# A change to a kernel

A Trainium2 kernel in raw Bass. Each change is traced through the code before it is run; then its result is given, and at the end why.

## The inputs

From the reference program:

~~~python
kernel_name = 'mk_adaln_d2_jaxref_r8_4f6504'
~~~

The reference program's inputs, by name, type and shape:

~~~text
L0_attn_x: float32 [1, 2048, 256]
L0_attn_wq: float32 [256, 256]
L0_attn_wk: float32 [256, 256]
L0_attn_wv: float32 [256, 256]
L0_attn_wo: float32 [256, 256]
L0_ffn_W: float32 [256, 256]
L0_ffn_bias: float32 [256]
L0_ffn_rw1: float32 [64, 256]
L0_ffn_rb1: float32 [64]
L0_ffn_rw2: float32 [32, 64]
L0_ffn_rb2: float32 [32]
L0_ffn_A: float32 [16, 16, 256]
L0_ffn_B: float32 [16, 256, 16]
L0_ffn_gates: float32 [16]
L0_c: float32 [1, 256]
L0_wmod: float32 [256, 1536]
L1_attn_slope_rate: float32 [16, 1, 1]
L1_attn_Wqkv: float32 [6144, 256]
L1_attn_Wg: float32 [2048, 256]
L1_attn_norm_w: float32 [2048]
L1_attn_Wo: float32 [256, 2048]
L1_ffn_W_up: float32 [1024, 256]
L1_ffn_W_gate: float32 [1024, 256]
L1_ffn_W_down: float32 [256, 1024]
L1_c: float32 [1, 256]
L1_wmod: float32 [256, 1536]
~~~

## The kernel

This version passes the check below. Parts that the changes do not touch are left out, as marked.

~~~python
from contextlib import ExitStack
import concourse.bass as bass
from concourse import mybir
F32 = mybir.dt.float32
BF16 = mybir.dt.bfloat16
U32 = mybir.dt.uint32
ALU = mybir.AluOpType
ACT = mybir.ActivationFunctionType
AX = mybir.AxisListType
P = 128
S = 2048
D = 256
KD = D // P
TILES = S // P
GT = 4
GROUPS = TILES // GT
GN = GT * P
LN_EPS = 1e-5
H0, DK = 16, 16
HG = 4
HGROUPS = H0 // HG
VW = 32
Q_PART = (0, 0, 1, 1, 0, 2)
K_PART = (0, 1, 0, 1, 2, 0)
TERMS = len(Q_PART) * DK
RHID, EXPERTS = 64, 16
# ... lines 27 to 32 left out
class Stage:
    def __init__(self, nc, ctx, stage, *names):
        self.nc = nc
        self.made = {n: ctx.enter_context(nc.semaphore(f"{stage}_{n}")) for n in names}
    def __getitem__(self, name):
        return self.made[name]
    def clear(self):
        for s in self.made.values():
            self.nc.gpsimd.sem_clear(s)
        self.nc.all_engine_barrier()
class Chain:
    def __init__(self, eng, sem):
        self.eng, self.sem, self.n = eng, sem, 0
    def did(self, ins):
        ins.then_inc(self.sem, 1)
        self.n += 1
    def settle(self):
        self.eng.wait_ge(self.sem, self.n)
    def link(self, ins):
        self.did(ins)
        self.settle()
LN_SEMS = ("ln_stats", "ln_std", "ln_xn", "ln_tr", "ln_ha", "ln_hv", "vec")
class Norm:
    def __init__(self, nc, ctx, name, ident, eps, banks):
        sb = lambda n, s: ctx.enter_context(nc.sbuf_tensor(f"{name}_{n}", s, F32))
# ... lines 58 to 62 left out
        self.ident, self.eps, self.banks = ident, eps, banks
# ... lines 64 to 86 left out
    def modulate(self, nc, a, v, sem, hT, scale1, shift):
# ... lines 88 to 95 left out
def modulation(nc, ctx, bank, mods, gates, ins):
    with ExitStack() as c:
        sb = lambda n, s: c.enter_context(nc.sbuf_tensor(f"mod_{n}", s, F32))
# ... lines 99 to 105 left out
        sem = Stage(nc, c, "mod", "load", "silu", "rep", "cols", "rows", "vec")
        with nc.Block() as block:
            @block.sync
            def _(sp):
                for l in range(2):
                    sp.dma_start(cT[:, l, :], ins[f"c{l}"]).then_inc(sem["load"], 16)
                    sp.dma_start(wm[:, l], ins[f"wmod{l}"]).then_inc(sem["load"], 16)
            @block.scalar
            def _(a):
                a.wait_ge(sem["load"], 64)
                nc.scalar.activation(scT[:], cT[:], ACT.Silu).then_inc(sem["silu"], 1)
            @block.tensor
            def _(pe):
# ... lines 119 to 127 left out
                for l in range(2):
                    for n, at in enumerate((2 * D, 5 * D)):
# ... lines 130 to 132 left out
                last.then_inc(sem["rows"], 1)
            @block.vector
            def _(v):
                chain = Chain(v, sem["vec"])
                chain.link(nc.vector.memset(ones[:], 1.0))
# ... lines 138 to 148 left out
                v.wait_ge(sem["rows"], 1)
                for l in range(2):
                    g = bank[1 + l][:].rearrange("p (n d) -> p n d", n=2)
                    chain.link(nc.vector.tensor_copy(mag[:, l], g))
                    chain.link(nc.vector.scalar_tensor_tensor(mag[:, l], mag[:, l], -1.0, mag[:, l], ALU.mult, ALU.max))
# ... lines 154 to 158 left out
def rope_front(nc, bank, x, v_all, ident, eps, mods, parts_dram, ins):
    with ExitStack() as c:
        sb = lambda n, s, dt=F32: c.enter_context(nc.sbuf_tensor(f"rf_{n}", s, dt))
        norm = Norm(nc, c, "rf", ident, eps, bank[0:2])
        hT = sb("hT", [P, KD, GN])
        wqk = sb("wqk", [P, KD, 2 * D])
        wv = sb("wv", [P, KD, D])
        cos = sb("cos", [P, TILES, DK])
        sin = sb("sin", [P, TILES, DK])
        straight = sb("straight", [P, 2, 2 * D])
        crossed = sb("crossed", [P, 2, 2 * D])
        turned = sb("turned", [P, GT, 2 * D])
        part = sb("part", [P, 4, 3, GN], BF16)
        rest = sb("rest", [P, 4, GN])
        sem = Stage(nc, c, "rf", *LN_SEMS, "load", "qk", "v", "turned", "vcopy", "tr", "high", "rest", "parts",
                    "pool", "store")
        heads = 2 * D // DK
        pairs = lambda ap: ap.rearrange("p (h i two) -> p h i two", i=DK // 2, two=2)
        def table(t, g, n):
            row = t[:, bass.ds(g * GT + n, 1), :].rearrange("p one (i two) -> p one i two", two=2)
            return row.to_broadcast([P, heads, DK // 2, 2])
        with nc.Block() as block:
            @block.sync
            def _(sp):
                sp.dma_start(wqk[:], ins["wqk"]).then_inc(sem["load"], 16)
                sp.dma_start(wv[:], ins["wv"]).then_inc(sem["load"], 16)
                sp.dma_start(cos[:], ins["cos"]).then_inc(sem["load"], 16)
                sp.dma_start(sin[:], ins["sin"]).then_inc(sem["load"], 16)
                sp.wait_ge(sem["load"], 64)
        sem.clear()
        with nc.Fori(0, GROUPS) as g:
            with nc.Block() as block:
                @block.vector
                def _(v):
                    chain = Chain(v, sem["vec"])
                    norm.vector(nc, v, chain, sem, x[:, bass.ds(g * GT, GT), :])
                    norm.modulate(nc, None, v, sem, hT, mods[:, 0, 0, 1, :], mods[:, 0, 0, 0, :])
                    for t in range(GT):
# ... lines 197 to 199 left out
                        chain.link(nc.vector.tensor_tensor(pairs(crossed[:, t % 2, :]),
                                                           pairs(bank[2][:])[:, :, :, ::-1],
                                                           table(sin, g, t), ALU.mult))
                        nc.vector.tensor_tensor(turned[:, t, :], straight[:, t % 2, :], crossed[:, t % 2, :],
                                                ALU.add).then_inc(sem["turned"], 1)
                    for j in range(4):
                        v.wait_ge(sem["high"], j + 1)
                        nc.vector.tensor_tensor(rest[:, j, :], bank[4 + j][:], part[:, j, 0, :],
                                                ALU.subtract).then_inc(sem["rest"], 1)
                @block.scalar
                def _(a):
                    norm.scalar_std(nc, a, sem)
                    norm.modulate(nc, a, None, sem, hT, mods[:, 0, 0, 1, :], mods[:, 0, 0, 0, :])
                    for t in range(GT):
                        a.wait_ge(sem["v"], t + 1)
                        nc.scalar.copy(v_all[:, bass.ds(g * GT + t, 1), :],
                                       bank[3][:, 0:D].unsqueeze(1)).then_inc(sem["vcopy"], 1)
                    for j in range(4):
                        a.wait_ge(sem["tr"], j + 1)
                        nc.scalar.copy(part[:, j, 0, :], bank[4 + j][:]).then_inc(sem["high"], 1)
                @block.tensor
                def _(pe):
                    norm.tensor(nc, pe, sem)
                    pe.wait_ge(sem["ln_ha"], 1)
                    pe.wait_ge(sem["ln_hv"], 1)
                    for t in range(GT):
                        if t:
                            pe.wait_ge(sem["turned"], t)
                        for k in range(KD):
                            last = nc.tensor.matmul(bank[2][:], hT[:, k, t * P:(t + 1) * P], wqk[:, k, :],
                                                    start=(k == 0), stop=(k == KD - 1))
                        last.then_inc(sem["qk"], 1)
                        if t:
                            pe.wait_ge(sem["vcopy"], t)
                        for k in range(KD):
                            last = nc.tensor.matmul(bank[3][:, 0:D], hT[:, k, t * P:(t + 1) * P], wv[:, k, :],
                                                    start=(k == 0), stop=(k == KD - 1))
                        last.then_inc(sem["v"], 1)
                    pe.wait_ge(sem["turned"], GT)
                    for j in range(4):
                        for t in range(GT):
                            last = nc.tensor.transpose(bank[4 + j][:, t * P:(t + 1) * P],
                                                       turned[:, t, j * P:(j + 1) * P], ident[:])
                        last.then_inc(sem["tr"], 1)
                @block.gpsimd
                def _(gp):
                    chain = Chain(gp, sem["pool"])
                    for j in range(4):
                        gp.wait_ge(sem["rest"], j + 1)
                        chain.link(nc.gpsimd.tensor_copy(part[:, j, 1, :], rest[:, j, :]))
                        nc.gpsimd.tensor_tensor(part[:, j, 2, :], rest[:, j, :], part[:, j, 1, :],
                                                ALU.subtract).then_inc(sem["parts"], 1)
                @block.sync
                def _(sp):
                    for j in range(4):
                        sp.wait_ge(sem["parts"], j + 1)
                        half = (j % 2) * P
                        dst = parts_dram[j // 2, :, half:half + P, bass.ds(g * GN, GN)].rearrange("c p s -> p c s")
# ... lines 258 to 460 stand in the diff
        sb = lambda n, s, dt=F32: c.enter_context(nc.sbuf_tensor(f"ff_{n}", s, dt))
        norm = Norm(nc, c, "ff", ident, eps, bank[0:2])
        hT = sb("hT", [P, KD, GN])
        stage = sb("stage", [P, GT, D])
        aT = sb("aT", [P, KD, GN])
        wo = sb("wo", [P, KD, D])
        wbase = sb("wbase", [P, KD, 2 * D])
        wexp = sb("wexp", [P, KD, D])
        rw1 = sb("rw1", [P, KD, RHID])
        rw2 = sb("rw2", [RHID, EXPERTS])
        rb1 = sb("rb1", [RHID, 1])
        rows = sb("rows", [1, 2, EXPERTS])
        brow = sb("brow", [1, EXPERTS])
        bias = sb("bias", [1, D])
        ones = sb("ones", [1, P])
        iota = sb("iota", [P, EXPERTS])
        sig = sb("sig", [RHID, GN])
        r1 = sb("r1", [RHID, GN])
        logit = sb("logit", [P, GT, EXPERTS])
        top = sb("top", [P, GT, 8])
        topi = sb("topi", [P, GT, 8], U32)
        topf = sb("topf", [P, GT, 2])
        gap = sb("gap", [P, 2, GT])
        sm = sb("sm", [P, 2, GT])
        coef = sb("coef", [P, 2, GT, EXPERTS])
        wxa = sb("wxa", [P, GT, D])
        wxaT = sb("wxaT", [P, KD, GN])
        upd = sb("upd", [P, GT, D])
        sem = Stage(nc, c, "ff", *LN_SEMS, "load", "stage", "atr", "aT", "y", "x1", "h1", "sig", "r1", "logit",
                    "gap", "sm", "base", "wxa", "wtr", "wxaT", "out")
        loads = (("wo", wo), ("wbase", wbase), ("wexp", wexp), ("rw1", rw1), ("rw2", rw2), ("rb1", rb1),
                 ("rows", rows), ("bias", bias), ("iota", iota))
        with nc.Block() as block:
            @block.sync
            def _(sp):
                for name, dst in loads:
                    sp.dma_start(dst[:], ins[name]).then_inc(sem["load"], 16)
            @block.vector
            def _(v):
                nc.vector.memset(ones[:], 1.0)
                v.wait_ge(sem["load"], 16 * len(loads))
                nc.vector.tensor_tensor(brow[:], rows[:, 0, :], rows[:, 1, :], ALU.add)
        sem.clear()
        with nc.Fori(0, GROUPS) as g:
            with nc.Block() as block:
                @block.scalar
                def _(a):
                    nc.scalar.copy(stage[:], attn[:, bass.ds(g * GT, GT), :]).then_inc(sem["stage"], 1)
                    a.wait_ge(sem["atr"], 1)
                    for k in range(KD):
                        last = nc.scalar.copy(aT[:, k, :], bank[k][:])
                    last.then_inc(sem["aT"], 1)
                    norm.scalar_std(nc, a, sem)
                    norm.modulate(nc, a, None, sem, hT, mods[:, 0, 1, 1, :], mods[:, 0, 1, 0, :])
# ... lines 515 to 519 left out
                    for k in range(KD):
                        last = nc.scalar.copy(wxaT[:, k, :], bank[k][:])
                    last.then_inc(sem["wxaT"], 1)
                @block.tensor
                def _(pe):
                    pe.wait_ge(sem["stage"], 1)
                    for k in range(KD):
                        for t in range(GT):
                            last = nc.tensor.transpose(bank[k][:, t * P:(t + 1) * P],
                                                       stage[:, t, k * P:(k + 1) * P], ident[:])
# ... lines 530 to 536 left out
                    norm.tensor(nc, pe, sem)
# ... lines 538 to 558 left out
                    for k in range(KD):
                        for t in range(GT):
                            last = nc.tensor.transpose(bank[k][:, t * P:(t + 1) * P],
                                                       wxa[:, t, k * P:(k + 1) * P], ident[:])
# ... lines 563 to 570 left out
                def _(v):
                    chain = Chain(v, sem["vec"])
                    x4 = x[:, bass.ds(g * GT, GT), :]
# ... lines 574 to 578 left out
                    chain.link(nc.vector.tensor_tensor(x4, x4, upd[:], ALU.add))
                    norm.vector(nc, v, chain, sem, x4)
                    norm.modulate(nc, None, v, sem, hT, mods[:, 0, 1, 1, :], mods[:, 0, 1, 0, :])
# ... lines 582 to 586 left out
                    chain.link(nc.vector.tensor_copy(logit[:], lg))
# ... lines 588 to 593 left out
                    nc.vector.tensor_tensor(gap[:, 1, :], top[:, :, 1], top[:, :, 0],
                                            ALU.subtract).then_inc(sem["gap"], 1)
# ... lines 596 to 617 left out
def decay_front(nc, bank, x, hT, ident, eps, mods):
    with ExitStack() as c:
        norm = Norm(nc, c, "df", ident, eps, bank[0:2])
        sem = Stage(nc, c, "df", *LN_SEMS)
        with nc.Fori(0, GROUPS) as g:
            h = hT[:, :, bass.ds(g * GN, GN)]
            with nc.Block() as block:
                @block.vector
                def _(v):
                    norm.vector(nc, v, Chain(v, sem["vec"]), sem, x[:, bass.ds(g * GT, GT), :])
                    norm.modulate(nc, None, v, sem, h, mods[:, 1, 0, 1, :], mods[:, 1, 0, 0, :])
                @block.scalar
                def _(a):
                    norm.scalar_std(nc, a, sem)
                    norm.modulate(nc, a, None, sem, h, mods[:, 1, 0, 1, :], mods[:, 1, 0, 0, :])
                @block.tensor
                def _(pe):
                    norm.tensor(nc, pe, sem)
            sem.clear()
def decay_attention(nc, bank, x, hT, ident, mods, gates, ins):
    with ExitStack() as c:
        sb = lambda n, s, dt=F32: c.enter_context(nc.sbuf_tensor(f"da_{n}", s, dt))
# ... lines 640 to 643 left out
        steps = sb("steps", [P, 4, P])
# ... lines 645 to 654 left out
        state = sb("state", [P, TILES, D1])
# ... lines 656 to 664 left out
        sem = Stage(nc, c, "da", "load", "small", "sneg", "dec", "dmask", "vec", "pool", "act", "proj", "evac", "ktr", "ktok",
                    "qd", "dl", "st", "sc", "sm", "o", "oT", "sq", "og", "y", "yadd", "ss", "rstd")
        PROJ, KTR, SC, DL, OB, YB = bank[0:2], bank[2], bank[3], bank[4], bank[5], bank[6:8]
        with nc.Block() as block:
            @block.sync
            def _(sp):
                sp.dma_start(nw[:], ins["nw"]).then_inc(sem["load"], 16)
                sp.dma_start(slope[:], ins["slope"]).then_inc(sem["load"], 16)
                sp.dma_start(steps[:], ins["steps"]).then_inc(sem["load"], 16)
                sp.wait_ge(sem["load"], 48)
            @block.vector
            def _(ve):
                nc.vector.memset(yacc[:], 0.0)
                nc.vector.memset(state[:, 0, :], 0.0)
                nc.vector.memset(ones[:], 1.0)
                nc.vector.memset(reps[:], RMS_EPS)
            @block.gpsimd
            def _(gp):
                nc.gpsimd.memset(ssum[:], 0.0)
# ... lines 684 to 690 left out
        order = first + second + third + fourth
        nth = {item: i for i, item in enumerate(order)}
        column = {"q": 0, "k": 2, "g": 4}
        with nc.Fori(0, PAIRS) as pr:
            with nc.Block() as block:
                @block.sync
                def _(sp):
                    sp.dma_start(w[:], ins["wpair"][bass.ds(pr, 1)].rearrange("o p k n -> (o p) k n")).then_inc(sem["load"], 16)
                    sp.dma_start(wo[:], ins["wo1"][bass.ds(pr, 1)].rearrange("o p k n -> (o p) k n")).then_inc(sem["load"], 16)
                @block.scalar
                def _(a):
# ... lines 702 to 708 left out
                    def drain(items):
                        for item in items:
                            kind, h, j = item
                            i = nth[item]
                            if item == ("k", 1, 0):
                                a.wait_ge(sem["ktr"], GROUPS)
                                a.wait_ge(sem["sc"], GROUPS)
# ... lines 716 to 718 left out
                            src = PROJ[i % 2][:]
                            if kind == "v":
                                dst, f = v[:, j:j + 2, :].rearrange("p t n -> p (t n)"), ACT.Silu
                            else:
                                at = slice(j * GN, (j + 1) * GN)
                                dst = {"q": qT[:, h, at], "k": kT[:, at], "g": gT[:, at]}[kind]
                                f = ACT.Tanh if kind == "g" else ACT.Silu
                            nc.scalar.activation(dst, src, f, scale=0.5 if kind == "g" else 1.0).then_inc(sem["evac"], 1)
                    def outs(h):
                        for j in range(GROUPS):
# ... lines 729 to 733 left out
                            nc.scalar.copy(oT[:, n % 2, :], OB[:]).then_inc(sem["oT"], 1)
# ... lines 735 to 741 left out
                def _(pe):
                    pe.wait_ge(sem["load"], 32)
# ... lines 744 to 774 left out
                    def block_scores(h, j):
# ... lines 776 to 782 left out
                        last.then_inc(sem["sc"], 1)
                    def deltas(h, j):
                        n = h * GROUPS + j
                        pe.wait_ge(sem["ktok"], n + 1)
                        pe.wait_ge(sem["evac"], nth[("v", 0, TILES - 2)] + 1)
                        if n:
                            pe.wait_ge(sem["st"], h * (TILES - 1) + j * GT)
# ... lines 790 to 794 left out
                    def attend(h, j):
                        n = h * GROUPS + j
                        pe.wait_ge(sem["sm"], n + 1)
                        pe.wait_ge(sem["st"], h * (TILES - 1) + j * GT + GT - 1)
# ... lines 799 to 838 left out
                def _(gp):
                    chain = Chain(gp, sem["pool"])
                    nc.gpsimd.tensor_copy(small[:, :, 0], slope[:, bass.ds(pr * 2, 2)])
                    nc.gpsimd.tensor_copy(small[:, :, 1], nw[:, bass.ds(pr * 2, 2)]).then_inc(sem["small"], 1)
                    def decay_queries(h):
                        gp.wait_ge(sem["evac"], nth[("q", h, GROUPS - 1)] + 1)
                        gp.wait_ge(sem["dec"], 1)
                        if h:
                            gp.wait_ge(sem["o"], GROUPS)
# ... lines 848 to 851 left out
                    def squares(h):
                        for j in range(GROUPS):
                            n = h * GROUPS + j
                            gp.wait_ge(sem["oT"], n + 1)
                            if n:
                                gp.wait_ge(sem["sq"], n)
# ... lines 858 to 865 left out
                def _(ve):
                    chain = Chain(ve, sem["vec"])
# ... lines 868 to 881 left out
                    def states(h, j):
# ... lines 883 to 886 left out
                        for b in range(j * GT, min(j * GT + GT, TILES - 1)):
                            if b:
                                ve.wait_ge(sem["st"], h * (TILES - 1) + b)
# ... lines 890 to 892 left out
                    def mask_scores(h, j):
                        n = h * GROUPS + j
                        ve.wait_ge(sem["sc"], n + 1)
# ... lines 896 to 922 left out
        with nc.Block() as block:
            @block.tensor
            def _(pe):
                for t in range(TILES):
                    last = nc.tensor.matmul(bank[0][:, t:t + 1], ssum[:, t * P:(t + 1) * P], ones[:], start=True, stop=True)
                last.then_inc(sem["ss"], 1)
            @block.scalar
            def _(a):
                a.wait_ge(sem["ss"], 1)
                nc.scalar.activation(rms[:, 0, :], bank[0][:, 0:TILES], ACT.Sqrt, bias=reps[:],
                                     scale=1.0 / F1).then_inc(sem["rstd"], 1)
            @block.vector
            def _(ve):
                chain = Chain(ve, sem["vec"])
                ve.wait_ge(sem["rstd"], 1)
                chain.link(nc.vector.reciprocal(rms[:, 1, :], rms[:, 0, :]))
                for t in range(TILES):
                    chain.did(nc.vector.scalar_tensor_tensor(yacc[:, t, :], yacc[:, t, :], rms[:, 1, t:t + 1],
                                                             gates[:, 1, 0, :], ALU.mult, ALU.mult))
                chain.settle()
                nc.vector.tensor_tensor(x[:], x[:], yacc[:], ALU.add)
        sem.clear()
def ternary_ffn(nc, bank, x, ident, eps, mods, gates, ins, out):
    with ExitStack() as c:
        sb = lambda n, s, dt=F32: c.enter_context(nc.sbuf_tensor(f"tf_{n}", s, dt))
        norm = Norm(nc, c, "tf", ident, eps, bank[0:2])
# ... lines 949 to 959 left out
        sem = Stage(nc, c, "tf", *LN_SEMS, "load", "abs", "sum", "up", "gate", "silu", "hid", "down", "store", "xdone")
# ... lines 961 to 963 left out
        with nc.Block() as block:
            @block.sync
            def _(sp):
                for i, name in enumerate(("wup", "wgate", "wdown")):
                    sp.dma_start(raw[:, i, :], ins[name]).then_inc(sem["load"], 16)
            @block.vector
            def _(v):
                chain = Chain(v, sem["vec"])
                nc.vector.memset(ones[:], 1.0)
                v.wait_ge(sem["load"], 48)
                nc.vector.tensor_reduce(asum[:], raw[:], AX.X, ALU.add, apply_absolute_value=True).then_inc(sem["abs"], 1)
                v.wait_ge(sem["sum"], 1)
                chain.link(nc.vector.tensor_scalar(scale[:], bank[0][:, 0:3], 1.0 / (D * DE), 1e-8, ALU.mult, ALU.add))
                chain.did(nc.vector.tensor_scalar(half[:, 0, :], scale[:], 0.5, None, ALU.mult))
                chain.link(nc.vector.tensor_scalar(half[:, 1, :], scale[:], -0.5, None, ALU.mult))
                for i in range(3):
                    chain.did(nc.vector.tensor_scalar(low[:], raw[:, i, :], half[:, 1, i:i + 1], None, ALU.is_lt))
                    chain.settle()
                    chain.link(nc.vector.scalar_tensor_tensor(tern[:, i, :], raw[:, i, :], half[:, 0, i:i + 1], low[:],
                                                              ALU.is_gt, ALU.subtract))
            @block.tensor
            def _(pe):
                pe.wait_ge(sem["abs"], 1)
                nc.tensor.matmul(bank[0][:, 0:3], ones[:], asum[:], start=True, stop=True).then_inc(sem["sum"], 1)
# ... lines 988 to 1017 left out
                def _(a):
                    norm.scalar_std(nc, a, sem)
                    norm.modulate(nc, a, None, sem, hT, mods[:, 1, 1, 1, :], mods[:, 1, 1, 0, :])
                    for e in range(KE):
                        a.wait_ge(sem["up"], e + 1)
                        if e >= 2:
                            a.wait_ge(sem["hid"], e - 1)
                        nc.scalar.activation(act[:, e % 2, :], bank[2 + e % 2][:], ACT.Silu,
                                             scale=scale[:, 0:1]).then_inc(sem["silu"], 1)
                @block.vector
                def _(v):
                    chain = Chain(v, sem["vec"])
# ... lines 1030 to 1046 left out
                def _(sp):
                    sp.wait_ge(sem["xdone"], 1)
                    sp.dma_start(out[:, bass.ds(g * GT, GT), :], x[:, bass.ds(g * GT, GT), :]).then_inc(sem["store"], 16)
                    sp.wait_ge(sem["store"], 16)
# ... lines 1051 to 1053 left out
        self.whole = whole
# ... lines 1055 to 1057 left out
def build(nc, ins, out, upto=99):
    parts_dram = nc.dram_tensor("qk_parts", [2, 3, D, S], BF16, kind="Internal").ap()
    with ExitStack() as ctx:
        sb = lambda n, s, dt=F32: ctx.enter_context(nc.sbuf_tensor(n, s, dt))
        bank = Banks(ctx.enter_context(nc.psum_tensor("psum", [P, 8, 512], F32)))
        x = sb("x", [P, TILES, D])
        ident = sb("ident", [P, P])
# ... lines 1065 to 1067 left out
        sem = Stage(nc, ctx, "top", "load")
        with nc.Block() as block:
            @block.sync
            def _(sp):
                sp.dma_start(x[:], ins["x"]).then_inc(sem["load"], 16)
                sp.dma_start(ident[:], ins["ident"]).then_inc(sem["load"], 16)
                sp.wait_ge(sem["load"], 32)
            @block.vector
            def _(v):
                nc.vector.memset(eps[:], LN_EPS)
        modulation(nc, ctx, bank, mods, gates, ins)
        with ExitStack() as c0:
            attn = c0.enter_context(nc.sbuf_tensor("attn", [P, TILES, D], F32))
            with nc.sbuf_tensor("v_all", [P, TILES, D], F32) as v_all:
# ... lines 1082 to 1084 left out
        with nc.sbuf_tensor("hT1", [P, KD, S], F32) as hT:
# ... lines 1086 to 1128 left out
    last = np.zeros((P, P), np.float32)
# ... lines 1130 to 1136 left out
def kernel(**inputs):
# ... lines 1138 to 1142 left out
    ins = {k: nc.dram_tensor(f"in_{k}", a.shape, mybir.dt.from_np(a.dtype), kind="ExternalInput").ap()
# ... lines 1144 to 1148 left out
~~~

## The check

Each version is built for the chip and then run in the instruction-level simulator with its race detector on. The run must end, and the outputs must be finite and agree with the reference within bounds. A version can fail by a data race, a semaphore race, a deadlock, NaN or inf, wrong values, a read of memory that it has not written, or a refusal by the build. The simulator fills memory that was never written with NaN and refuses most reads of bytes that still belong to an earlier tile.

## Change 1, to the kernel above

~~~diff
--- before.py
+++ after.py
@@ -258,203 +258,253 @@
                         sp.dma_start(dst, part[:, j]).then_inc(sem["store"], 16)
                     sp.wait_ge(sem["store"], 64)
             sem.clear()
+def attention_order():
+    order = []
+    steps = [(gi, cq) for gi in range(2) for cq in range(GROUPS)]
+    coming = [(s, piece) for s, (_, cq) in enumerate(steps) for piece in pieces(cq)]
+    dve = pe = 0.0
+    ready = {}
+    def maximum():
+        nonlocal dve, pe
+        s, piece = coming.pop(0)
+        order.append(("max", s, piece))
+        pe += piece[4] / 2400
+        dve = max(dve, pe) + piece[4] / 960 + 0.07
+        if not coming or coming[0][0] != s:
+            ready[s] = dve + 4.0
+    shifted, to_turn = -1, None
+    for s, (gi, cq) in enumerate(steps):
+        for kb in range(GT * (cq + 1)):
+            while s not in ready or (coming and dve < pe + 1.0) or (shifted < s and pe < ready[s] and coming):
+                maximum()
+            for near in (s, s + 1):
+                if shifted < near and near in ready and (near == s or pe > ready[near]):
+                    order.append(("shift", near))
+                    shifted = near
+            order.append(("exp", s, kb))
+            pe += 3.4 * (GN - max(0, kb - GT * cq) * P) / 1000
+            if kb == 1 and to_turn is not None:
+                order.append(("turn", to_turn))
+        to_turn = s
+    return steps, order + [("turn", to_turn)]
+def pieces(cq):
+    return [(t * HG + h, h, t, p, GN if p < cq else P * (t + 1))
+            for t in range(GT) for h in range(HG) for p in range(cq + 1)]
 def rope_attention(nc, bank, v_all, attn, ident, parts_dram, ins):
+    steps, order = attention_order()
     with ExitStack() as c:
         sb = lambda n, s, dt=F32: c.enter_context(nc.sbuf_tensor(f"ra_{n}", s, dt))
-        kst = sb("kst", [P, HG, S], BF16)
-        qst = sb("qst", [P, HG, S], BF16)
-        vg = sb("vg", [P, TILES, HG, VW])
+        kst = sb("kst", [P, 2, HG, S], BF16)
+        qst = sb("qst", [P, 2, HG, S], BF16)
+        vg = sb("vg", [P, 2, TILES, HG, VW])
         prob = sb("prob", [P, 2, HG, GN])
         sums = sb("sums", [P, GN])
-        pm = sb("pm", [P, GT * HG, GROUPS])
-        negm = sb("negm", [P, 2, GT * HG])
+        pm = sb("pm", [P, 2, GT * HG, GROUPS])
+        negm = sb("negm", [P, len(steps), GT * HG])
         nrest = sb("nrest", [P, 2, GT * HG])
-        mp = sb("mp", [P, GT * HG, VW], BF16)
+        mp = sb("mp", [P, len(steps), GT * HG, VW], BF16)
         rec = sb("rec", [P, GT, HG])
         mask_f = sb("mask_f", [P, 2, P])
         mask = sb("mask", [P, 2, P], BF16)
         identb = sb("identb", [P, P], BF16)
-        sem = Stage(nc, c, "ra", "load", "ready", "vg", "pm", "red", "neg", "mp", "trm", "shift", "sc", "exp",
+        sem = Stage(nc, c, "ra", "load", "next", "vg", "pm", "red", "neg", "mp", "trm", "shift", "sc", "exp",
                     "av", "avs", "trn", "norm", "vec", "pool")
-        PM, ST, AV, TR = bank[0:2], (2, 4), bank[6], bank[7]
+        PM, ST, AV, TR = bank[0:3], bank[3:6], bank[6], bank[7]
         TRb = TR[:].bitcast(BF16)
-        def pieces(cq):
-            return [(t * HG + h, h, t, p, GN if p < cq else P * (t + 1))
-                    for t in range(GT) for h in range(HG) for p in range(cq + 1)]
-        first_piece = [sum(len(pieces(j)) for j in range(cq)) for cq in range(GROUPS + 1)]
-        first_block = [sum(GT * j + GT for j in range(cq)) for cq in range(GROUPS + 1)]
+        LOADS = 16 * 2 * len(Q_PART)
+        first_piece = [sum(len(pieces(cq)) for _, cq in steps[:s]) for s in range(len(steps) + 1)]
+        first_block = [sum(GT * (cq + 1) for _, cq in steps[:s]) for s in range(len(steps) + 1)]
+        def load_stacks(sp, gi, group, done):
+            for side, dst, parts in ((0, qst, Q_PART), (1, kst, K_PART)):
+                for j, which in enumerate(parts):
+                    src = parts_dram[side, which, bass.ds(group * (HG * DK), HG * DK), :]
+                    sp.dma_start(dst[j * DK:(j + 1) * DK, gi, :, :],
+                                 src.rearrange("(h r) s -> r h s", r=DK)).then_inc(done, 16)
         with nc.Block() as block:
             @block.sync
             def _(sp):
                 sp.dma_start(mask_f[:], ins["mask"]).then_inc(sem["load"], 16)
+                load_stacks(sp, 0, 0, sem["next"])
+                sp.wait_ge(sem["next"], LOADS)
             @block.vector
             def _(v):
-                nc.vector.memset(kst[TERMS:P, :, :], 1.0)
+                nc.vector.memset(kst[TERMS:P, 0], 1.0)
                 nc.vector.memset(mp[:], 0.0)
                 nc.vector.tensor_copy(identb[:], ident[:])
-                chain = Chain(v, sem["vec"])
-                chain.link(nc.vector.memset(vg[:], 0.0))
-                nc.vector.memset(vg[:, :, :, DK:DK + 1], 1.0)
                 v.wait_ge(sem["load"], 16)
                 nc.vector.tensor_copy(mask[:], mask_f[:])
+            @block.gpsimd
+            def _(gp):
+                nc.gpsimd.memset(kst[TERMS:P, 1], 1.0)
+                chain = Chain(gp, sem["pool"])
+                chain.link(nc.gpsimd.memset(vg[:], 0.0))
+                nc.gpsimd.memset(vg[:, :, :, :, DK:DK + 1], 1.0)
         sem.clear()
-        with nc.Fori(0, HGROUPS) as g:
+        with nc.Fori(0, HGROUPS // 2) as turn:
             with nc.Block() as block:
                 @block.sync
                 def _(sp):
-                    for side, dst, order in ((0, qst, Q_PART), (1, kst, K_PART)):
-                        for j, which in enumerate(order):
-                            src = parts_dram[side, which, bass.ds(g * (HG * DK), HG * DK), :]
-                            sp.dma_start(dst[j * DK:(j + 1) * DK, :, :],
-                                         src.rearrange("(h r) s -> r h s", r=DK)).then_inc(sem["load"], 16)
+                    load_stacks(sp, 1, turn * 2 + 1, sem["load"])
+                    sp.wait_ge(sem["av"], first_block[GROUPS])
+                    load_stacks(sp, 0, 2 - turn * 2, sem["next"])
+                    sp.wait_ge(sem["next"], LOADS)
                 @block.gpsimd
                 def _(gp):
                     chain = Chain(gp, sem["pool"])
-                    src = v_all[:, :, bass.ds(g * (HG * DK), HG * DK)].rearrange("p t (h d) -> p t h d", h=HG)
-                    nc.gpsimd.tensor_copy(vg[:, :, :, 0:DK], src).then_inc(sem["vg"], 1)
-                    for cq in range(GROUPS):
-                        gp.wait_ge(sem["neg"], cq + 1)
-                        if cq:
-                            gp.wait_ge(sem["trm"], cq)
-                        m = negm[:, cq % 2, :]
-                        r = nrest[:, cq % 2, :]
-                        chain.link(nc.gpsimd.tensor_copy(mp[:, :, 0], m))
-                        chain.link(nc.gpsimd.tensor_tensor(r, m, mp[:, :, 0], ALU.subtract))
-                        chain.link(nc.gpsimd.tensor_copy(mp[:, :, 1], r))
-                        nc.gpsimd.tensor_tensor(mp[:, :, 2], r, mp[:, :, 1], ALU.subtract).then_inc(sem["mp"], 1)
+                    for gi in range(2):
+                        src = v_all[:, :, bass.ds((turn * 2 + gi) * (HG * DK), HG * DK)]
+                        last = nc.gpsimd.tensor_copy(vg[:, gi, :, :, 0:DK],
+                                                     src.rearrange("p t (h d) -> p t h d", h=HG))
+                    last.then_inc(sem["vg"], 1)
+                    for s in range(len(steps)):
+                        gp.wait_ge(sem["neg"], s + 1)
+                        m, r, to = negm[:, s, :], nrest[:, s % 2, :], mp[:, s]
+                        chain.link(nc.gpsimd.tensor_copy(to[:, :, 0], m))
+                        chain.link(nc.gpsimd.tensor_tensor(r, m, to[:, :, 0], ALU.subtract))
+                        chain.link(nc.gpsimd.tensor_copy(to[:, :, 1], r))
+                        nc.gpsimd.tensor_tensor(to[:, :, 2], r, to[:, :, 1], ALU.subtract).then_inc(sem["mp"], 1)
                 @block.vector
                 def _(v):
                     chain = Chain(v, sem["vec"])
-                    def normalize(cq):
-                        v.wait_ge(sem["trn"], cq + 1)
+                    def normalize(s):
+                        gi, cq = steps[s]
+                        v.wait_ge(sem["trn"], s + 1)
                         tr = TR[:].rearrange("p (t h w) -> p t h w", t=GT, h=HG)
                         chain.link(nc.vector.reciprocal(rec[:], tr[:, :, :, DK]))
-                        dst = attn[:, cq * GT:(cq + 1) * GT, bass.ds(g * (HG * DK), HG * DK)]
+                        dst = attn[:, cq * GT:(cq + 1) * GT, bass.ds((turn * 2 + gi) * (HG * DK), HG * DK)]
                         nc.vector.tensor_tensor(dst.rearrange("p t (h d) -> p t h d", h=HG), tr[:, :, :, 0:DK],
                                                 rec[:].unsqueeze(3).to_broadcast([P, GT, HG, DK]),
                                                 ALU.mult).then_inc(sem["norm"], 1)
-                    for cq in range(GROUPS):
-                        todo = pieces(cq)
-                        for i, (row, h, t, p, w) in enumerate(todo):
-                            n = first_piece[cq] + i
+                    n, waiting = 0, None
+                    for entry in order:
+                        if entry[0] == "max":
+                            s, (row, h, t, p, w) = entry[1:]
                             v.wait_ge(sem["pm"], n + 1)
-                            nc.vector.tensor_reduce(pm[:, row, p:p + 1], PM[n % 2][:, 0:w], AX.X,
+                            nc.vector.tensor_reduce(pm[:, s % 2, row, p:p + 1], PM[n % 3][:, 0:w], AX.X,
                                                     ALU.max).then_inc(sem["red"], 1)
-                            if cq >= 2 and i == len(todo) // 2:
-                                normalize(cq - 2)
-                        v.wait_ge(sem["red"], first_piece[cq + 1])
-                        if cq >= 2:
-                            v.wait_ge(sem["mp"], cq - 1)
-                        nc.vector.tensor_reduce(negm[:, cq % 2, :], pm[:, :, 0:cq + 1], AX.X, ALU.max,
-                                                negate=True).then_inc(sem["neg"], 1)
-                    for cq in range(GROUPS - 2, GROUPS):
-                        normalize(cq)
+                            n += 1
+                            if n == first_piece[s + 1]:
+                                v.wait_ge(sem["red"], n)
+                                nc.vector.tensor_reduce(negm[:, s, :], pm[:, s % 2, :, 0:steps[s][1] + 1], AX.X,
+                                                        ALU.max, negate=True).then_inc(sem["neg"], 1)
+                            if waiting is not None and n >= waiting[1]:
+                                normalize(waiting[0])
+                                waiting = None
+                        if entry[0] == "turn":
+                            if waiting is not None:
+                                normalize(waiting[0])
+                            waiting = (entry[1], n + 3)
+                        if entry[0] == "shift" and waiting is not None:
+                            normalize(waiting[0])
+                            waiting = None
+                    normalize(waiting[0])
                 @block.scalar
                 def _(a):
+                    def take_sums(s):
+                        a.wait_ge(sem["av"], first_block[s + 1])
+                        if s:
+                            a.wait_ge(sem["trn"], s)
+                        nc.scalar.copy(sums[:], AV[:]).then_inc(sem["avs"], 1)
                     e = 0
-                    for cq in range(GROUPS):
-                        a.wait_ge(sem["trm"], cq + 1)
-                        for h in range(HG):
-                            last = nc.scalar.copy(qst[TERMS:P, h, cq * GN:(cq + 1) * GN],
-                                                  TRb[h * VW:(h + 1) * VW, 0:GN])
-                        last.then_inc(sem["shift"], 1)
-                        for kb in range(GT * (cq + 1)):
+                    for entry in order:
+                        if entry[0] == "shift":
+                            s = entry[1]
+                            gi, cq = steps[s]
+                            a.wait_ge(sem["trm"], s + 1)
+                            for h in range(HG):
+                                last = nc.scalar.copy(qst[TERMS:P, gi, h, cq * GN:(cq + 1) * GN],
+                                                      TRb[h * VW:(h + 1) * VW, 0:GN])
+                            last.then_inc(sem["shift"], 1)
+                        if entry[0] == "exp":
+                            s, kb = entry[1:]
+                            gi, cq = steps[s]
                             off = max(0, kb - GT * cq) * P
-                            b = first_block[cq] + kb
-                            for hp in range(2):
-                                if b >= 2:
-                                    a.wait_ge(sem["av"], b - 1)
+                            b = first_block[s] + kb
+                            if b >= 2:
+                                a.wait_ge(sem["av"], b - 1)
+                            for h in range(HG):
                                 a.wait_ge(sem["sc"], e + 1)
-                                lo = ST[e % 2]
-                                nc.scalar.activation(prob[:, b % 2, 2 * hp:2 * hp + 2, off:GN],
-                                                     bank.whole[:, lo:lo + 2, off:GN], ACT.Exp,
+                                nc.scalar.activation(prob[:, b % 2, h, off:GN], ST[e % 3][:, off:GN], ACT.Exp,
                                                      scale=float(DK) ** -0.5).then_inc(sem["exp"], 1)
                                 e += 1
-                        a.wait_ge(sem["av"], first_block[cq + 1])
-                        if cq:
-                            a.wait_ge(sem["trn"], cq)
-                        nc.scalar.copy(sums[:], AV[:]).then_inc(sem["avs"], 1)
+                            if kb == 1 and s:
+                                take_sums(s - 1)
+                    take_sums(len(steps) - 1)
                 @block.tensor
                 def _(pe):
-                    pe.wait_ge(sem["load"], 16 * 2 * len(Q_PART))
-                    state = {"n": 0, "e": 0}
-                    def maxima(cq, todo):
-                        for row, h, t, p, w in todo:
-                            n = state["n"]
-                            if n >= 2:
-                                pe.wait_ge(sem["red"], n - 1)
-                            q = qst[0:TERMS, h, cq * GN + t * P:cq * GN + (t + 1) * P]
-                            last = nc.tensor.matmul(PM[n % 2][:, 0:w], q, kst[0:TERMS, h, p * GN:p * GN + w],
-                                                    start=True, stop=(p < cq))
-                            if p == cq:
-                                last = nc.tensor.matmul(PM[n % 2][:, w - P:w], identb[:], mask[:, 0, :],
-                                                        start=False, stop=True)
-                            last.then_inc(sem["pm"], 1)
-                            state["n"] += 1
-                    def shift(cq):
-                        pe.wait_ge(sem["mp"], cq + 1)
-                        if cq >= 2:
-                            pe.wait_ge(sem["norm"], cq - 1)
-                        for t in range(GT):
-                            last = nc.tensor.transpose(TRb[:, t * P:(t + 1) * P],
-                                                       mp[:, t * HG:(t + 1) * HG, :].rearrange("p h w -> p (h w)"),
-                                                       identb[:])
-                        last.then_inc(sem["trm"], 1)
-                    def turn_sums(cq):
-                        pe.wait_ge(sem["avs"], cq + 1)
-                        if cq + 1 < GROUPS:
-                            pe.wait_ge(sem["shift"], cq + 2)
-                        else:
-                            pe.wait_ge(sem["norm"], cq)
-                        for t in range(GT):
-                            last = nc.tensor.transpose(TR[:, t * P:(t + 1) * P], sums[:, t * P:(t + 1) * P], ident[:])
-                        last.then_inc(sem["trn"], 1)
-                    def scores(cq, kb):
+                    n = e = turned = shifted = 0
+                    def values(s, kb):
+                        gi, cq = steps[s]
                         off = max(0, kb - GT * cq) * P
-                        diagonal = kb >= GT * cq
-                        for hp in range(2):
-                            e = state["e"]
-                            if e >= 2:
-                                pe.wait_ge(sem["exp"], e - 1)
-                            for h in (2 * hp, 2 * hp + 1):
-                                out = bank[ST[e % 2] + h % 2]
-                                last = nc.tensor.matmul(out[:, off:GN], kst[:, h, kb * P:(kb + 1) * P],
-                                                        qst[:, h, cq * GN + off:(cq + 1) * GN],
-                                                        start=True, stop=not diagonal)
-                                if diagonal:
-                                    last = nc.tensor.matmul(out[:, off:off + P], identb[:], mask[:, 1, :],
-                                                            start=False, stop=True)
-                            last.then_inc(sem["sc"], 1)
-                            state["e"] += 1
-                    def values(cq, kb):
-                        off = max(0, kb - GT * cq) * P
-                        b = first_block[cq] + kb
-                        pe.wait_ge(sem["exp"], 2 * b + 2)
-                        if kb == 0 and cq:
-                            pe.wait_ge(sem["avs"], cq)
+                        b = first_block[s] + kb
+                        pe.wait_ge(sem["exp"], HG * (b + 1))
+                        if kb == 0 and s:
+                            pe.wait_ge(sem["avs"], s)
                         for h in range(HG):
-                            last = nc.tensor.matmul(AV[h * VW:(h + 1) * VW, off:GN], vg[:, kb, h, :],
+                            last = nc.tensor.matmul(AV[h * VW:(h + 1) * VW, off:GN], vg[:, gi, kb, h, :],
                                                     prob[:, b % 2, h, off:GN], start=(kb == 0),
                                                     stop=(kb == GT * (cq + 1) - 1), skip_group_check=True)
                         last.then_inc(sem["av"], 1)
-                    maxima(0, pieces(0))
                     pe.wait_ge(sem["vg"], 1)
-                    for cq in range(GROUPS):
-                        shift(cq)
-                        ahead = pieces(cq + 1) if cq + 1 < GROUPS else []
-                        blocks, done = GT * (cq + 1), 0
-                        pe.wait_ge(sem["shift"], cq + 1)
-                        for kb in range(blocks + 1):
-                            if kb < blocks:
-                                scores(cq, kb)
-                            if kb:
-                                values(cq, kb - 1)
-                            if kb == 1 and cq:
-                                turn_sums(cq - 1)
-                            upto = len(ahead) * min(kb + 1, blocks) // blocks
-                            maxima(cq + 1, ahead[done:upto])
-                            done = upto
-                    turn_sums(GROUPS - 1)
+                    behind = None
+                    for entry in order:
+                        s = entry[1]
+                        gi, cq = steps[s]
+                        if entry[0] == "max":
+                            row, h, t, p, w = entry[2]
+                            if n == first_piece[GROUPS]:
+                                pe.wait_ge(sem["load"], LOADS)
+                            if n >= 3:
+                                pe.wait_ge(sem["red"], n - 2)
+                            q = qst[0:TERMS, gi, h, cq * GN + t * P:cq * GN + (t + 1) * P]
+                            last = nc.tensor.matmul(PM[n % 3][:, 0:w], q, kst[0:TERMS, gi, h, p * GN:p * GN + w],
+                                                    start=True, stop=(p < cq))
+                            if p == cq:
+                                last = nc.tensor.matmul(PM[n % 3][:, w - P:w], identb[:], mask[:, 0, :],
+                                                        start=False, stop=True)
+                            last.then_inc(sem["pm"], 1)
+                            n += 1
+                        if entry[0] == "shift":
+                            pe.wait_ge(sem["mp"], s + 1)
+                            if turned:
+                                pe.wait_ge(sem["norm"], turned)
+                            for t in range(GT):
+                                rows = mp[:, s, t * HG:(t + 1) * HG, :].rearrange("p h w -> p (h w)")
+                                last = nc.tensor.transpose(TRb[:, t * P:(t + 1) * P], rows, identb[:])
+                            last.then_inc(sem["trm"], 1)
+                            shifted += 1
+                        if entry[0] == "exp":
+                            kb = entry[2]
+                            off = max(0, kb - GT * cq) * P
+                            diagonal = kb >= GT * cq
+                            if kb == 0:
+                                pe.wait_ge(sem["shift"], s + 1)
+                            for h in range(HG):
+                                if e >= 3:
+                                    pe.wait_ge(sem["exp"], e - 2)
+                                last = nc.tensor.matmul(ST[e % 3][:, off:GN], kst[:, gi, h, kb * P:(kb + 1) * P],
+                                                        qst[:, gi, h, cq * GN + off:(cq + 1) * GN],
+                                                        start=True, stop=not diagonal)
+                                if diagonal:
+                                    last = nc.tensor.matmul(ST[e % 3][:, off:off + P], identb[:], mask[:, 1, :],
+                                                            start=False, stop=True)
+                                last.then_inc(sem["sc"], 1)
+                                e += 1
+                            if behind is not None:
+                                values(*behind)
+                            behind = (s, kb)
+                        if entry[0] == "turn":
+                            if s == len(steps) - 1:
+                                values(*behind)
+                            pe.wait_ge(sem["avs"], s + 1)
+                            pe.wait_ge(sem["shift"], shifted)
+                            if turned:
+                                pe.wait_ge(sem["norm"], turned)
+                            for t in range(GT):
+                                last = nc.tensor.transpose(TR[:, t * P:(t + 1) * P], sums[:, t * P:(t + 1) * P],
+                                                           ident[:])
+                            last.then_inc(sem["trn"], 1)
+                            turned += 1
             sem.clear()
 def routed_ffn(nc, bank, x, attn, ident, eps, mods, gates, ins):
     with ExitStack() as c:
~~~

### Trace

1. The single hunk rewrites `rope_attention`.
- New `attention_order()` and `pieces`: one static list of max, shift, exp and turn entries over 8 steps, `s` = (gi, cq).
- `kst`, `qst`, `vg`, `pm` gain a slot dim of 2; `negm` and `mp` gain one slot per step.
- New semaphore `next`. PSUM: `PM` banks 0-2, `ST` banks 3-5, `AV` bank 6, `TR` bank 7.
- Prologue: loads slot 0 on `next`; GpSimd memsets `kst[TERMS:P, 1]` and `vg`.
- The loop runs 2 turns. SP loads slot 1 on `load`, waits on `av`, reloads slot 0 on `next`.
- The vector, scalar and tensor streams all walk `order`.

2. SBUF bytes per partition. TERMS = 96. `kst` 32768, `qst` 32768, `vg` 2·16·4·32·4 = 16384, `prob` 16384, `sums` 2048, `mp` 8·16·32·2 = 8192, `pm` 512, `negm` 512, `nrest` 128, `rec` 64, masks 1536, `identb` 256: about 109 KiB. With `x`, `attn` and `v_all` at 16 KiB each, about 157 KiB. The Trainium skill (SBUF — State Buffer) gives about 208 KiB usable, so this fits. `Banks` is left out; slices such as `bank[0:2]` and `bank[6:8]` are indexed per bank elsewhere.

3. Counts. Pieces per step are 16(cq+1), so `first_piece` = 0, 16, 48, 96, 160, 176, 208, 256, 320. `first_block` = 0, 4, 12, 24, 40, 44, 52, 64, 80. LOADS = 192. `exp` and `sc` reach 320.

4. Shape of `order`. For s=0, kb=0 the loop emits 16 max entries until `ready[0]` exists, more while `pe < ready[0]`, then ("shift", 0). Shift s is always emitted at or before exp(s,0). Shift s+1 may appear inside step s. Turn s−1 follows exp(s,1), once per step. All max entries of step s precede shift s, since `ready` is set at the last piece.

5. Slot 0 reload. Could it overwrite data still being read? `sp.wait_ge(sem["av"], first_block[GROUPS])` waits for 40, given by values(3,15). That is issued after exp(4,0), so after every max and score matmul of steps 0-3. The Trainium skill (TensorE: Matmul & The Clock Gate) states matmuls complete in program order, so those reads are finished. The DMA writes partitions 0-95; the scalar shift copies write 96-127. Groups: turn 0 uses 0 and 1 and fetches `2 - 0` = 2; turn 1 uses 2 and 3 and fetches 0, unused but in range. `sp.wait_ge(sem["next"], LOADS)` lands it before the clear.

6. Slot 1 load. PE runs `pe.wait_ge(sem["load"], LOADS)` at n = 160, the first max of step 4, which precedes every gi=1 score. All 12 DMAs are needed for 192. The prologue's `load` = 16 is cleared by `sem.clear()`.

7. Initial writes. `kst[96:128]` is set for both slots. `mp` is zeroed whole. `vg` is zeroed, then its ones column follows `chain.link`. The GpSimd memset starts at partition 96, a quadrant start, in SBUF. `qst[96:128, gi, h, cq·512...]` is written by shift s, and `pe.wait_ge(sem["shift"], s + 1)` precedes scores at kb=0. Both `vg` copies: only the last increments `vg`; GpSimd is FIFO per Q7 core, each core keeps its partitions, and PE waits `vg` ≥ 1.

8. `PM` ring. Piece n writes bank n%3 after `red` ≥ n−2: n=3 needs reduce 0 done; n=319 needs reduce 316, bank 1. The vector reads after `pm` ≥ n+1. Closed.

9. `pm` reuse. Step s+2 rewrites `pm[:, s % 2]`, which the `negm` reduce of step s read. No wait on `neg` stands on the vector queue. The old kernel had the same write-after-read with a single slot and the very next instruction; here at least 16 reduces intervene on an in-order queue, each behind `v.wait_ge(sem["pm"], ...)`. The read-after-write is closed by `v.wait_ge(sem["red"], n)`. `negm` and `mp` have one slot per step, so the dropped `mp` and `trm` waits are not needed within a turn.

10. `nrest[:, s % 2]`. Step s+2 writes `r` after the `chain.link` of its first copy, same partitions per core, following step s's last read in queue order. Low risk.

11. `ST` ring and `prob`. Score e waits `exp` ≥ e−2, freeing bank e%3. The activation waits `sc` ≥ e+1. `prob[b % 2]` waits `av` ≥ b−1, that is values(b−2). values(b) waits `exp` ≥ 4(b+1). Cycle? Scores of block b+1 need `exp` ≥ 4b+2..4b+5. The last needs the first activation of block b+1, which needs `av` ≥ b, from values(b−1), issued after the scores of block b, earlier in the PE stream. No cycle.

12. `AV` and `sums` at a step boundary. PE: scores(s,0), values(s−1,last), scores(s,1), values(s,0) waiting `avs` ≥ s. Scalar: four activations of (s,1), then `take_sums(s-1)`. Those activations, b = first_block[s]+1, need `av` ≥ first_block[s], already given, and `sc` from scores(s,1). `take_sums` needs the same `av` and `trn` ≥ s−1, from turn s−2, issued in step s−1. So `avs` reaches s. Activation (s,2) needs values(s,0), already ahead. The last turn runs `values(*behind)` first, giving `av` = 80; step 7's final `take_sums` needs `trn` ≥ 7, given at exp(7,1).

13. Bank 7, all pairs.
- Shift write against earlier normalize reads: `pe.wait_ge(sem["norm"], turned)`.
- Turn write against shift copies: `pe.wait_ge(sem["shift"], shifted)`; against normalize: `norm` ≥ turned.
- Shift s+1 write against scalar copy of shift s: exp(s,0) comes between them unless both are emitted in the same `for near` pass. That needs `shifted < s` at kb=0 and `pe > ready[s+1]`. Is that reachable? At s=0 the loop stops at the first `pe` ≥ ready[0]. Step 0 pieces sum to 5120 columns: `pe` ≈ 2.1, `dve` ≈ 6.5, ready[0] ≈ 10.5. Step 1 adds 13312 columns: `pe` ≈ 7.7, `dve` ≈ 22.6, ready[1] ≈ 26.6. The loop stops near `pe` 10.5, below ready[1]. In general ready[s+1] exceeds ready[s] by at least 6.4. If `shifted < s` at kb=0, then at the last block of s−1 `pe` ≤ ready[s] (or s was not ready), one block adds at most 0.44 for that last diagonal block, and the loop raises `pe` only to ready[s] by steps of at most 0.21. So `pe` < ready[s+1]; the double shift is not emitted, and `pe.wait_ge(sem["shift"], s + 1)` separates them.

14. Deadlock through `norm`. At a shift entry the vector first runs the pending `normalize`; at a turn entry it runs the previous one. Both need only an earlier `trn`. Shift s needs `mp` ≥ s+1, from `neg`, from reduces of max entries earlier in the list. A deferred normalize waits on a turn PE issued earlier in the list; PE's turn t waits `norm` ≥ t, which the vector delivers at that entry at the latest. After the final turn `waiting` is set, so `normalize(waiting[0])` is valid. `rec` is rewritten after `trn` ≥ s+1, which followed `norm` ≥ s.

15. Accumulation. Each score bank opens with `start=True`, the mask adds on columns just written. `AV` heads sit in separate quadrants.

16. Weighing. No certain fault appears. The riskiest new access is the mid-turn reload of slot 0, closed by `sp.wait_ge(sem["av"], first_block[GROUPS])`; next is shift after shift on bank 7, closed by the spacing of `ready`. The `pm` write-after-read remains a small possibility of a race report. The forecast is a pass.

Verdict before the run: it passes the check (chance of passing: 80 in 100).

### Result

The version failed with a data race.

~~~text
RaceCondition: Serialization hazard (Pool instruction with Q7 core 0 writing SBUF partitions 96-111 then Pool instruction with Q7 core 6 writing SBUF partitions 96-111): the earlier instruction is Pool instruction #41 and engine Pool is only synchronized with Pool instructions through #40 when the current instruction issues; two Q7 cores both reading, or both writing, the same 16 SBUF partitions at the same time can corrupt data and hang the Pool engine (seen on trn2 hardware). Make the Pool engine wait for the earlier instruction's completion before it issues the current one.
Earlier instruction:
I-618 :  PL Memset out=[dt.bfloat16@ra_kst_set+1581056:[[16384, 32], [1, 8192]]] mode=Const constant=16256 
Current instruction:
I-619 :  PL Memset out=[dt.float32@ra_vg_set:[[4096, 128], [1, 4096]]] mode=Const constant=0  update:S[ra_pool]++1
~~~

## Trying a fix

The message names two consecutive Pool memsets. I-618, Pool instruction #41, is `nc.gpsimd.memset(kst[TERMS:P, 1], 1.0)`: 32 partitions from 96. Cores are counted from the operand's start partition, so core 0 writes 96-111. I-619 is the `vg[:]` memset over 128 partitions from 0, where core 6 writes 96-111. Pool is synchronized only through #40, so both cores can write those partitions at once, although the byte ranges differ. The change set this off by moving both memsets to GpSimd with `chain.link` starting only at `vg`. The repair here makes Pool wait for the `kst` memset before issuing the next one. Linking it does so; moving it last would only shift the hazard to the ones column's memset. Other printed Pool instructions in `rope_attention` start at partition 0.

~~~diff
--- before.py
+++ after.py
@@ -336,6 +336,6 @@
             @block.gpsimd
             def _(gp):
-                nc.gpsimd.memset(kst[TERMS:P, 1], 1.0)
                 chain = Chain(gp, sem["pool"])
+                chain.link(nc.gpsimd.memset(kst[TERMS:P, 1], 1.0))
                 chain.link(nc.gpsimd.memset(vg[:], 0.0))
                 nc.gpsimd.memset(vg[:, :, :, :, DK:DK + 1], 1.0)
~~~

The `kst` memset now raises `pool` to 1 and Pool waits for it before the `vg` memset, which raises it to 2; the ones memset follows that wait. `sem.clear()` resets the count before the loop's new `Chain`, so no count moves elsewhere and no memory is added. The remaining risk is a fault in the loop that the early stop hid, above all on bank 7 or in the slot 0 reload; their printed waits appear closed. Chance of passing: 86 in 100.

The patched version passed the check.

The run confirms that the linked `kst` memset removes the reported hazard and that the check then finds no other fault; the patched version was not run on a chip. The patch cures the fault and gives up only the overlap between the two memsets' cores. "moving both memsets to GpSimd" is too wide: `kst` slot 0 stays on the vector engine. Putting slot 1's memset there too would also remove the hazard.

## Why change 1 failed

The deciding rule is the message's own: two Q7 cores must not both write, or both read, the same 16 partitions at once. The Trainium skill (GPSIMD Engine Reference) adds that consecutive Pool instructions are no barrier between cores. Before the change, vector memsets did this work, with no Q7 core involved. On trn2 such an overlap has been seen to corrupt data and hang the engine; whether the cores meet depends on timing.

The trace in hindsight. Step 7 visited the line and closed on legality: "The GpSimd memset starts at partition 96, a quadrant start, in SBUF." It named the next Pool instruction, the `vg` memset, only for its own ordering and never set it against the `kst` memset, and further on it assumed "each core keeps its partitions". That holds for the two `vg` copies, whose operands all start at partition 0, but not for the two memsets: a core keeps its partitions only between operands with the same start. The printed block showed the sign: an unlinked Pool write starting at partition 96, directly followed by one starting at partition 0.

Step 13's gap holds: `ready[s+1]` exceeds `ready[s]` by at least 5120/960 + 16·0.07, about 6.45. Its claim that exp(s,0) comes between shift s and shift s+1 unless both are emitted in one pass is false. Shift s can be emitted inside step s−1 and shift s+1 just before exp(s,0). The printed costs give this for shifts 4 and 5: `pe` is about 113 at the start of step 4, above ready[5], about 110.3. So `pe.wait_ge(sem["shift"], s + 1)` does not separate that pair, and step 16 is wrong to call it closed by the spacing of `ready`. What separates it is `pe.wait_ge(sem["exp"], e - 2)` in the blocks between them, since those activations follow the shift copies on the scalar queue.

Step 16 ranked the `pm` write-after-read as the remaining risk; the patched version keeps those lines and the simulator did not report them.

To carry over. When a change leaves two GpSimd compute instructions whose operands start at different partitions with no wait between them, check whether two different Q7 cores would both read, or both write, the same 16 partitions, even in different tensors. If so, the Pool engine must wait for the earlier instruction's completion before it issues the later one.
